# A change to a kernel

A Trainium2 kernel in raw Bass. Each change is traced through the code before it is run; then its result is given, and at the end why.

## The inputs

From the reference program:

~~~python
kernel_name = 'mk_prb_d1_jaxref_r8_a0e742'
~~~

The reference program's inputs, by name, type and shape:

~~~text
L0_attn_X: float32 [8, 256, 128]
L0_attn_W_q: float32 [128, 128]
L0_attn_W_k: float32 [128, 128]
L0_attn_W_v: float32 [128, 128]
L0_attn_b_q: float32 [128]
L0_attn_b_k: float32 [128]
L0_attn_b_v: float32 [128]
L0_ffn_Wqkv: float32 [6, 128, 3072]
L0_ffn_q_scale: float32 [6, 64]
L0_ffn_k_scale: float32 [6, 64]
L0_ffn_Wo: float32 [6, 1024, 128]
L0_ffn_ln_g: float32 [6, 128]
L0_ffn_ln_b: float32 [6, 128]
L0_ffn_W1: float32 [6, 128, 682]
L0_ffn_b1: float32 [6, 682]
L0_ffn_W2: float32 [6, 341, 128]
L0_ffn_b2: float32 [6, 128]
~~~

## The kernel

This version passes the check below. Parts that the changes do not touch are left out, as marked.

~~~python
from contextlib import ExitStack
import concourse.bass as bass
import numpy as np
from concourse import mybir
F32 = mybir.dt.float32
F32R = mybir.dt.float32r
BF16 = mybir.dt.bfloat16
ALU = mybir.AluOpType
ACT = mybir.ActivationFunctionType
AX = mybir.AxisListType
P = 128
SEQS, LEN = 8, 256
TILES = LEN // P
DEPTH, HEADS, DH, WIN = 6, 16, 64, 32
INNER = HEADS * DH
HD = DH // 2
PAIRS = HEADS // 2
HID = int(P * 4 * 2 / 3)
HCH = 3
HLAST = HID - 2 * P
STEPS = DEPTH * SEQS
CH = 512
CHH = CH // DH
QKV = 3 * INNER
WLOADS = 8
MASKED = -1.0e30
FIRST, LAST = 2, STEPS - 2
EPS = 1e-5
def nth(per, n, e):
    value = n * per + e
    if isinstance(value, int):
        return max(0, value)
    assert value.min_val > 0
    return value
def live(n):
    return not isinstance(n, int) or 0 <= n < STEPS
def program(nc, X, Wq, Wk, Wv, bq, bk, bv, Wqkv, q_scale, k_scale, Wo, ln_g, ln_b, W1, b1, W2, b2,
            rot_base, masks, ident_f, out):
    ctx = ExitStack()
    with ctx:
        def sb(name, cols, dt=F32):
            return ctx.enter_context(nc.sbuf_tensor(name, [P, cols], dt))
        def sem(name):
            return ctx.enter_context(nc.semaphore(name))
        ident = sb("ident", P)
        identh = sb("identh", P, BF16)
        identr = sb("identr", P, F32R)
        mask = sb("mask", 2 * 64, BF16)
        maskf = sb("maskf", 2 * 64)
        x_tok = sb("x_tok", SEQS * TILES * P)
        acc = sb("acc", SEQS * TILES * P)
        w_qkv = sb("w_qkv", 2 * QKV)
        w_o = sb("w_o", 2 * PAIRS * P)
        w_1 = sb("w_1", 2 * 2 * HID)
        w_2 = sb("w_2", 2 * HCH * P)
        b_1 = sb("b_1", 2 * 2 * HID)
        gain = sb("gain", DEPTH)
        shift = sb("shift", DEPTH)
        rbase = sb("rbase", 4 * TILES * DH)
        scales = sb("scales", 2 * DEPTH * DH)
        rtab = sb("rtab", DEPTH * 4 * TILES * DH)
        xin = sb("xin", TILES * P)
        xs = sb("xs", LEN)
        sq = sb("sq", 2 * CH)
        t1 = sb("t1", 2 * CH)
        t2 = sb("t2", 2 * CH)
        rot = sb("rot", TILES * 4 * CH)
        n2 = sb("n2", TILES * 2 * HEADS)
        n2c = sb("n2c", TILES * 2 * HEADS)
        rnorm = sb("rnorm", TILES * 2 * HEADS)
        minus_half = sb("minus_half", HEADS)
        eps = sb("eps", TILES)
        qz = sb("qz", PAIRS * 8 * 64)
        kt = sb("kt", PAIRS * (WIN + LEN))
        v = sb("v", TILES * INNER)
        vb = sb("vb", TILES * INNER)
        es = sb("es", 2 * CH)
        m8 = sb("m8", 2 * PAIRS, F32R)
        s8 = sb("s8", 2 * PAIRS)
# ... lines 80 to 84 left out
        stat = sb("stat", TILES * 6)
        mv = sb("mv", TILES * 2)
        ve = sb("ve", TILES)
        rstd = sb("rstd", TILES)
        xn = sb("xn", TILES * P)
        xg = sb("xg", LEN)
        gt = sb("gt", TILES * HID)
        am = sb("am", TILES * HID)
        ht = sb("ht", TILES * HCH * P)
        aw = sb("aw", 3 * P)
        abq = sb("abq", 2)
        abv = sb("abv", P)
        st0 = sb("st0", SEQS * TILES * 6)
        mv0 = sb("mv0", SEQS * TILES * 2)
        ve0 = sb("ve0", SEQS * TILES)
        rs0 = sb("rs0", SEQS * TILES)
        axin = sb("axin", LEN)
        ax = sb("ax", LEN)
        aq = sb("aq", LEN)
        ak = sb("ak", LEN)
        av = sb("av", 2 * LEN)
        am2 = sb("am2", TILES)
        ap_ = sb("ap_", TILES * LEN)
        as2 = sb("as2", TILES)
        ar2 = sb("ar2", TILES)
        apt = sb("apt", TILES * LEN)
        bank = [ctx.enter_context(nc.psum_tensor(f"bank{i}", [P, CH], F32)) for i in range(8)]
        pQ = bank[0:2]
        pT, pS, pP, pO, pF, pG = bank[2:8]
        pH = (pG, pF)
        pV = (pG, pG, pS, pO)
        s_const = sem("s_const")
        s_x = sem("s_x")
        s_w = sem("s_w")
        s_zero = sem("s_zero")
        s_rbase = sem("s_rbase")
        s_xready = sem("s_xready")
        s_xin = sem("s_xin")
        s_xt = sem("s_xt")
        s_xs = sem("s_xs")
        s_qk = sem("s_qk")
        s_vp = sem("s_vp")
        s_sq = sem("s_sq")
        s_t1 = sem("s_t1")
        s_rot = sem("s_rot")
        s_n2 = sem("s_n2")
        s_add = sem("s_add")
        s_n2c = sem("s_n2c")
        s_rn = sem("s_rn")
        s_qsc = sem("s_qsc")
# ... lines 135 to 178 left out
        s_out = sem("s_out")
        def layer(n):
            return n // SEQS
        def par(n):
            return (n // SEQS) % 2
        def tokens(t, n, T, k=1):
            return t[:, bass.ds((n % SEQS) * (TILES * P) + T * P, k * P)]
        def heads(a):
            return a.rearrange("p (h c) -> p h c", c=DH)
        def table(n, kind, T, half=None):
            off = layer(n) * (4 * TILES * DH) + (kind * TILES + T) * DH
            w = DH
            if half is not None:
                off, w = off + half * (DH // 2), DH // 2
            return rtab[:, bass.ds(off, w)].unsqueeze(1).to_broadcast([P, CHH, w])
        def over(a, k, w):
            return a.unsqueeze(2).to_broadcast([P, k, w])
# ... lines 196 to 200 left out
        def some(s):
            return not isinstance(s, int) or 0 <= s < SEQS
        block = ctx.enter_context(nc.Block())
        def chunk_of(i):
            return i * CH, (i if i < 4 else None)
        @block.sync
        def _(sp):
            sp.dma_start(acc[:, :].rearrange("p (s t c) -> p s t c", s=SEQS, t=TILES),
                         X.rearrange("s (t p) c -> p s t c", p=P)).then_inc(s_x, 16)
            for dst, src in ((ident[:, :], ident_f), (maskf[:, :], masks),
                             (rbase[:, :], rot_base),
                             (aw[:, 0:P], Wq), (aw[:, P:2 * P], Wk), (aw[:, 2 * P:3 * P], Wv),
                             (abq[:, 0:1], bq.rearrange("(p a) -> p a", a=1)),
                             (abq[:, 1:2], bk.rearrange("(p a) -> p a", a=1)),
                             (abv[:, :], bv.partition_broadcast(P)),
                             (scales[:, 0:DEPTH * DH], q_scale.rearrange("l c -> (l c)").partition_broadcast(P)),
                             (scales[:, DEPTH * DH:], k_scale.rearrange("l c -> (l c)").partition_broadcast(P)),
                             ):
                sp.dma_start(dst, src).then_inc(s_const, 16)
            for dst, src in ((gain, ln_g), (shift, ln_b)):
                sp.dma_start(dst[:, :], src.rearrange("l c -> c l"), allow_slow_non_contiguous=True)\
                  .then_inc(s_const, 16)
            def weights(l):
                p = l % 2
                sp.dma_start(w_qkv[:, bass.ds(p * QKV, QKV)], Wqkv[bass.ds(l * P, P), :]).then_inc(s_w, 16)
                sp.dma_start(w_o[:, bass.ds(p * PAIRS * P, PAIRS * P)].rearrange("p (a c) -> p a c", a=PAIRS),
                             Wo[bass.ds(l * INNER, INNER), :].rearrange("(a p) c -> p a c", p=P)).then_inc(s_w, 16)
                sp.dma_start(w_1[:, bass.ds(p * 2 * HID, 2 * HID)], W1[bass.ds(l * P, P), :]).then_inc(s_w, 16)
                for j in range(HCH):
                    rows = P if j < 2 else HLAST
                    sp.dma_start(w_2[0:rows, bass.ds(p * HCH * P + j * P, P)],
                                 W2[bass.ds(l * HID + j * P, rows), :]).then_inc(s_w, 16)
                sp.dma_start(w_2[HLAST:HLAST + 1, bass.ds(p * HCH * P + 2 * P, P)], b2[bass.ds(l, 1), :])\
                  .then_inc(s_w, 16)
                sp.dma_start(b_1[:, bass.ds(p * 2 * HID, 2 * HID)],
                             b1[bass.ds(l, 1), :].to_broadcast([P, 2 * HID])).then_inc(s_w, 16)
            weights(0)
            weights(1)
            def copy_v(n):
                sp.wait_ge(s_v, nth(4, n, 3))
                sp.dma_start(vb[WIN:P, 0:INNER], v[0:P - WIN, 0:INNER]).then_inc(s_vb0, 16)
                sp.wait_ge(s_ot, nth(4, n, 0))
                if isinstance(n, int) and n == 0:
                    sp.wait_ge(s_v, 4)
                sp.dma_start(vb[0:WIN, INNER:], v[P - WIN:P, 0:INNER]).then_inc(s_vb1, 16)
                sp.dma_start(vb[WIN:P, INNER:], v[0:P - WIN, INNER:]).then_inc(s_vb1, 16)
            sp.wait_ge(s_zero, 2)
            copy_v(0)
            with sp.Fori(1, SEQS) as n:
                copy_v(n)
            for l in range(1, DEPTH):
                for n in range(l * SEQS, l * SEQS + 3):
                    copy_v(n)
                if l < DEPTH - 1:
                    sp.wait_ge(s_xready, l * SEQS + SEQS)
                    weights(l + 1)
                with sp.Fori(l * SEQS + 3, (l + 1) * SEQS) as n:
                    copy_v(n)
            sp.wait_ge(s_fin, 1)
            sp.dma_start(out.rearrange("s (t p) c -> p s t c", p=P),
                         acc[:, :].rearrange("p (s t c) -> p s t c", s=SEQS, t=TILES)).then_inc(s_out, 16)
            sp.wait_ge(s_out, 16)
        NCONST = 13
        @block.gpsimd
        def _(pool):
            g = nc.gpsimd
            g.memset(minus_half[:, :], -0.5)
            g.memset(eps[:, :], EPS)
            g.memset(qz[:, :], 0.0)
            g.memset(kt[:, :], 0.0)
            g.memset(xs[:, :], 0.0)
            g.memset(xf[:, :], 0.0).then_inc(s_zero, 1)
            pool.wait_ge(s_l0, 2 * SEQS * TILES)
            g.tensor_scalar(ve0[:, :].unsqueeze(2), mv0[:, :].rearrange("p (k a) -> p k a", a=2)[:, :, 1:2],
                            EPS, 1.0, ALU.add, ALU.mult).then_inc(s_l0p, 1)
            pool.wait_ge(s_l0p, 1)
            g.tensor_tensor(rs0[:, :], ve0[:, :], minus_half[:, 0:SEQS * TILES], ALU.pow).then_inc(s_l0p, 1)
            pool.wait_ge(s_const, 16 * NCONST)
            rt = rtab[:, :].rearrange("p (l k t c) -> p l k t c", l=DEPTH, k=4, t=TILES)
            rb = rbase[:, :].rearrange("p (k t c) -> p k t c", k=4, t=TILES)
            sc = scales[:, :].rearrange("p (z l c) -> p z l c", z=2, l=DEPTH)
            for z in range(2):
                for T in range(TILES):
                    g.tensor_tensor(rt[:, :, 2 * z, T, :], sc[:, z],
                                    rb[:, 2 * z, T, :].unsqueeze(1).to_broadcast([P, DEPTH, DH]), ALU.mult)
                    for h in range(2):
                        last = g.tensor_tensor(
                            rt[:, :, 2 * z + 1, T, h * HD:(h + 1) * HD], sc[:, z, :, (1 - h) * HD:(2 - h) * HD],
                            rb[:, 2 * z + 1, T, h * HD:(h + 1) * HD].unsqueeze(1).to_broadcast([P, DEPTH, HD]),
                            ALU.mult)
            last.then_inc(s_rbase, 1)
            def add(n, T, m):
                i = 4 * T + m
                pool.wait_ge(s_rot, nth(8, n, i + 1))
                pool.wait_ge(s_qt, nth(8, n - 1, 4 * T + 4))
                b = (m % 2) * CH
                g.tensor_tensor(rot[:, i * CH:(i + 1) * CH], t1[:, b:b + CH], t2[:, b:b + CH], ALU.add)\
                 .then_inc(s_add, 1)
            def norms(n, T, k):
                w = slice((2 * T + k) * HEADS, (2 * T + k + 1) * HEADS)
                pool.wait_ge(s_n2c, nth(4, n, 2 * T + k + 1))
                if k:
                    pool.wait_ge(s_ksc, nth(4, n - 1, 2 * T + 2))
                g.tensor_tensor(rnorm[:, w], n2c[:, w], minus_half[:, :], ALU.pow).then_inc(s_rn, 1)
            def scale_q(n, T, m):
                pool.wait_ge(s_add, nth(8, n, 4 * T + m + 1))
                pool.wait_ge(s_rn, nth(4, n, 2 * T + 1))
                c = heads(rot[:, (4 * T + m) * CH:(4 * T + m + 1) * CH])
                r = rnorm[:, T * 2 * HEADS + m * CHH:T * 2 * HEADS + (m + 1) * CHH]
                g.tensor_tensor(c, c, over(r, CHH, DH), ALU.mult).then_inc(s_qsc, 1)
            def divide(n, u):
                pool.wait_ge(s_rec, nth(4, n, u + 1))
                e = heads(es[:, (u % 2) * CH:(u % 2 + 1) * CH])
                g.tensor_tensor(e, e, over(r8[:, (u % 2) * PAIRS:(u % 2 + 1) * PAIRS], PAIRS, DH), ALU.mult)\
                 .then_inc(s_p, 1)
            def rstd_(n):
                pool.wait_ge(s_mv, nth(2, n, 2))
                g.tensor_tensor(ve[:, :].unsqueeze(2), mv[:, :].rearrange("p (k a) -> p k a", a=2)[:, :, 1:2],
                                eps[:, :].unsqueeze(2), ALU.add).then_inc(s_ve, 1)
                pool.wait_ge(s_ve, nth(1, n, 1))
                g.tensor_tensor(rstd[:, :], ve[:, :], minus_half[:, 0:TILES], ALU.pow).then_inc(s_rstd, 1)
# ... lines 322 to 363 left out
        def _(act):
            a = nc.scalar
            act.wait_ge(s_const, 16 * NCONST)
            act.wait_ge(s_zero, 2)
            def first_copy_p(s):
                act.wait_ge(s_a["pt"], nth(1, s, 1))
                act.wait_ge(s_a["o"], nth(1, s - 1, 1))
                a.activation(apt[:, :], pP[:, :], ACT.Copy).then_inc(s_a["pte"], 1)
            def first_copy_x(s):
                act.wait_ge(s_a["t"], nth(1, s, 1))
                act.wait_ge(s_a["qkv"], nth(3, s - 1, 3))
                a.activation(ax[:, :], pT[:, 0:LEN], ACT.Copy).then_inc(s_a["x"], 1)
            def first_bias(s):
                act.wait_ge(s_a["qkv"], nth(3, s, 1))
                act.wait_ge(s_a["s"], nth(1, s - 1, 1))
                a.activation(aq[:, :], pQ[0][:, 0:LEN], ACT.Identity, bias=abq[:, 0:1]).then_inc(s_a["q"], 1)
                act.wait_ge(s_a["qkv"], nth(3, s, 2))
                a.activation(ak[:, :], pQ[1][:, 0:LEN], ACT.Identity, bias=abq[:, 1:2]).then_inc(s_a["k"], 1)
            def first_exps(s):
                act.wait_ge(s_a["neg"], nth(1, s, 1))
                act.wait_ge(s_a["pt"], nth(1, s - 1, 1))
                act.wait_ge(s_a["rec"], nth(1, s - 1, 1))
                for T in range(TILES):
                    a.activation(ap_[:, T * LEN:(T + 1) * LEN], pS[:, T * LEN:(T + 1) * LEN], ACT.Exp,
                                 scale=float(P) ** -0.5, bias=am2[:, T:T + 1],
                                 accum_out=as2[:, T:T + 1]).then_inc(s_a["exp"], 1)
            def first_attention(s):
                if some(s - 1):
                    first_copy_p(s - 1)
                if some(s + 1):
                    first_copy_x(s + 1)
                if some(s):
                    first_exps(s)
                if some(s + 1):
                    first_bias(s + 1)
            for s in (-1, 0, 1):
                first_attention(s)
            with act.Fori(2, SEQS - 1) as s:
                first_attention(s)
            for s in (SEQS - 1, SEQS):
                first_attention(s)
            def copy_in(n):
                act.wait_ge(s_xready, nth(1, n, 1))
                act.wait_ge(s_xt, nth(1, n - 1, 1))
                a.activation(xin[:, :], tokens(x_tok, n, 0, TILES), ACT.Copy).then_inc(s_xin, 1)
            def residual(n):
                act.wait_ge(s_mid, nth(2, n, 2))
                a.activation(tokens(x_tok, n, 0, TILES), xm[:, :], ACT.Copy).then_inc(s_res, 1)
            def shifted(n, T):
                act.wait_ge(s_xt, nth(1, n, 1))
                act.wait_ge(s_vp, nth(4, n - 1, 2 * T + 2))
                a.activation(xs[0:64, T * P:(T + 1) * P], pT[0:64, T * P:(T + 1) * P], ACT.Copy).then_inc(s_xs, 1)
                lo = max(1, T * P)
                a.activation(xs[64:P, lo:(T + 1) * P], pT[64:P, lo - 1:(T + 1) * P - 1], ACT.Copy)\
                 .then_inc(s_xs, 1)
            def square(n, T, m):
                i = 4 * T + m
                act.wait_ge(s_qk, nth(8, n, i + 1))
                act.wait_ge(s_n2, nth(8, n, i - 1))
                a.activation(sq[:, (m % 2) * CH:(m % 2 + 1) * CH], pQ[m % 2][:, :], ACT.Square).then_inc(s_sq, 1)
            def copy_v(n, T, c):
                act.wait_ge(s_vp, nth(4, n, 2 * T + c + 1))
                act.wait_ge(s_av, nth(4, n - 1, 2 * T + 1))
                act.wait_ge(s_vb1, nth(32, n - 1, 32))
                if T == 0:
                    act.wait_ge(s_vb0, nth(16, n - 1, 16))
                a.activation(v[:, T * INNER + c * CH:T * INNER + (c + 1) * CH], pV[2 * T + c][:, :], ACT.Copy)\
                 .then_inc(s_v, 1)
            def take_qk(n, T, g):
                act.wait_ge(s_qt, nth(8, n, 4 * T + g + 1))
                act.wait_ge(s_s, nth(4, n - 1, 2 if T == 0 and g < 2 else 4))
                pr = slice(4 * (g % 2), 4 * (g % 2) + 4)
                src = pT[:, :].rearrange("p (a w q) -> p a w q", a=4, w=4)
                if g < 2:
                    for h in range(2):
                        r = slice(64 * h, 64 * h + 64)
                        a.activation(qz5[r, pr, 4 * T:4 * T + 4, h, :], src[r], ACT.Copy).then_inc(s_qte, 1)
                else:
                    a.activation(kt3[:, pr, WIN + T * P:WIN + (T + 1) * P],
                                 pT[:, :].rearrange("p (a t) -> p a t", a=4), ACT.Copy).then_inc(s_qte, 1)
            def exps(n, u):
                act.wait_ge(s_sub, nth(4, n, u + 1))
                act.wait_ge(s_pt, nth(4, n, u - 1))
                a.activation(es[:, (u % 2) * CH:(u % 2 + 1) * CH], pS[:, :], ACT.Exp, scale=8.0)\
                 .then_inc(s_exp, 1)
            def take_p(n, u):
                act.wait_ge(s_pt, nth(4, n, u + 1))
                act.wait_ge(s_av, nth(4, n, u - 1))
                src = pP[:, :].rearrange("p (a s c) -> p a s c", a=4, s=2)
                for odd in range(2):
                    for s in range(2):
                        a.activation(pz4[64 * s:64 * s + 64, u % 2, odd::2, s, :],
                                     src[64 * odd:64 * odd + 64, :, s, :], ACT.Copy).then_inc(s_pte, 1)
            def take_o(n, u):
                T, al = u // 2, 1 - u % 2
                act.wait_ge(s_av, nth(4, n, u + 1))
                act.wait_ge(s_wo, nth(2, n - 1, T + 1))
                a.activation(ot6[:, :, T, :, al, :], pO[:, :].rearrange("p (a s q) -> p a s q", a=PAIRS, s=2),
                             ACT.Copy).then_inc(s_ot, 1)
            def shifted_f(n):
                act.wait_ge(s_f1, nth(1, n, 1))
                a.activation(xf[0:64, :], pF[0:64, 0:LEN], ACT.Copy).then_inc(s_xf, 1)
                a.activation(xf[64:P, 1:LEN], pF[64:P, 0:LEN - 1], ACT.Copy).then_inc(s_xf, 1)
            def gelu(n):
                act.wait_ge(s_gt, nth(2, n, 2))
                a.activation(gt[:, :], gt[:, :], ACT.Gelu).then_inc(s_gg, 1)
            def take_h(n):
                act.wait_ge(s_f5, nth(1, n, 1))
                for T in range(TILES):
                    o = T * HCH * P
                    a.activation(ht[:, o:o + 2 * P], pH[T][:, 0:2 * P], ACT.Copy).then_inc(s_ht, 1)
                    a.activation(ht[0:HLAST, o + 2 * P:o + 3 * P], pH[T][0:HLAST, 2 * P:3 * P], ACT.Copy)\
                     .then_inc(s_ht, 1)
            def iteration(n):
                nx, m = n + 1, n - 1
                if live(n):
                    copy_v(n, 1, 1)
                if live(nx):
                    shifted(nx, 0)
                if live(m):
                    take_p(m, 3)
                if live(nx):
                    shifted(nx, 1)
                    square(nx, 0, 0)
                if live(n):
                    exps(n, 0)
                if live(m):
                    take_o(m, 3)
                if live(m - 1):
                    take_h(m - 1)
                if live(nx):
                    square(nx, 0, 1)
                if live(n):
                    take_p(n, 0)
# ... lines 498 to 549 left out
            for n in range(-1, FIRST):
                iteration(n)
            with act.Fori(FIRST, LAST) as n:
                iteration(n)
            for n in range(LAST, STEPS + 2):
                iteration(n)
        @block.vector
        def _(dve):
            d = nc.vector
            d.memset(vb[:, :], 0.0)
            d.memset(pz[:, :], 0.0)
            d.memset(ht[:, :], 1.0)
            dve.wait_ge(s_const, 16 * NCONST)
            d.tensor_copy(identh[:, :], ident[:, :])
            d.tensor_copy(identr[:, :], ident[:, :])
            d.tensor_copy(mask[:, :], maskf[:, :]).then_inc(s_zero, 1)
            dve.wait_ge(s_x, 16)
            for k in range(SEQS * TILES):
                d.bn_stats(st0[:, k * 6:(k + 1) * 6], acc[:, k * P:(k + 1) * P]).then_inc(s_l0, 1)
            dve.wait_ge(s_l0, SEQS * TILES)
            for k in range(SEQS * TILES):
                d.bn_aggr(mv0[:, k * 2:(k + 1) * 2], st0[:, k * 6:(k + 1) * 6]).then_inc(s_l0, 1)
            dve.wait_ge(s_l0p, 2)
            for s in range(SEQS):
                for k in range(TILES * s, TILES * (s + 1)):
                    last = d.tensor_scalar(x_tok[:, k * P:(k + 1) * P], acc[:, k * P:(k + 1) * P],
                                           mv0[:, 2 * k:2 * k + 1], rs0[:, k:k + 1], ALU.subtract, ALU.mult)
                last.then_inc(s_xready, 1)
            def first_take_in(s):
                dve.wait_ge(s_xready, nth(1, s, 1))
                dve.wait_ge(s_a["t"], nth(1, s - 1, 1))
                d.tensor_copy(axin[:, :], x_tok[:, bass.ds(s * LEN, LEN)]).then_inc(s_a["xin"], 1)
            def first_maxima(s):
                dve.wait_ge(s_a["s"], nth(1, s, 1))
                dve.wait_ge(s_a["exp"], nth(2, s - 1, 2))
                d.tensor_reduce(am2[:, :], pS[:, :].rearrange("p (t k) -> p t k", t=TILES), op=ALU.max, axis=AX.X)\
                 .then_inc(s_a["max"], 1)
                dve.wait_ge(s_a["max"], nth(1, s, 1))
                d.tensor_scalar(am2[:, :], am2[:, :], -float(P) ** -0.5, None, ALU.mult).then_inc(s_a["neg"], 1)
            def first_bias(s):
                dve.wait_ge(s_a["qkv"], nth(3, s, 3))
                dve.wait_ge(s_a["o"], nth(1, s - 2, 1))
                d.tensor_tensor(av[:, bass.ds((s % 2) * LEN, LEN)].rearrange("p (t c) -> p t c", t=TILES),
                                pG[:, 0:LEN].rearrange("p (t c) -> p t c", t=TILES),
                                abv[:, :].unsqueeze(1).to_broadcast([P, TILES, P]), ALU.add).then_inc(s_a["v"], 1)
            def first_add(s):
                dve.wait_ge(s_a["rec"], nth(1, s, 1))
                dve.wait_ge(s_a["o"], nth(1, s, 1))
                for T in range(TILES):
                    o = acc[:, bass.ds(s * LEN + T * P, P)]
                    last = d.scalar_tensor_tensor(out=o, in0=pO[:, T * P:(T + 1) * P], scalar=ar2[:, T:T + 1],
                                                  in1=o, op0=ALU.mult, op1=ALU.add)
                last.then_inc(s_a["done"], 1)
            def first_reciprocals(s):
                dve.wait_ge(s_a["exp"], nth(2, s, 2))
                dve.wait_ge(s_a["done"], nth(1, s - 1, 1))
                d.reciprocal(ar2[:, :], as2[:, :]).then_inc(s_a["rec"], 1)
            def first_attention(s):
                if some(s):
                    first_maxima(s)
                if some(s + 2):
                    first_take_in(s + 2)
                if some(s + 1):
                    first_bias(s + 1)
                if some(s - 1):
                    first_add(s - 1)
                if some(s):
                    first_reciprocals(s)
            for s in (-2, -1, 0, 1):
                first_attention(s)
            with dve.Fori(2, SEQS - 2) as s:
                first_attention(s)
            for s in (SEQS - 2, SEQS - 1, SEQS):
                first_attention(s)
            dve.wait_ge(s_rbase, 1)
            def rotate(n, T, m):
                i, kind, b = 4 * T + m, 2 * (m // 2), (m % 2) * CH
                dve.wait_ge(s_sq, nth(8, n, i + 1))
                dve.wait_ge(s_add, nth(8, n, i - 1))
                src = heads(pQ[m % 2][:, :])
                d.tensor_tensor(heads(t1[:, b:b + CH]), src, table(n, kind, T), ALU.mult).then_inc(s_t1, 1)
                o2 = heads(t2[:, b:b + CH])
                d.tensor_tensor(o2[:, :, 0:HD], src[:, :, HD:], table(n, kind + 1, T, 0), ALU.mult)
                d.tensor_tensor(o2[:, :, HD:], src[:, :, 0:HD], table(n, kind + 1, T, 1), ALU.mult)\
                 .then_inc(s_rot, 1)
                d.tensor_reduce(n2[:, T * 2 * HEADS + m * CHH:T * 2 * HEADS + (m + 1) * CHH],
                                heads(sq[:, b:b + CH]), op=ALU.add, axis=AX.X).then_inc(s_n2, 1)
                if m % 2:
                    c = 2 * T + m // 2
                    w = slice(c * HEADS, (c + 1) * HEADS)
                    dve.wait_ge(s_n2, nth(8, n, i + 1))
                    dve.wait_ge(s_rn, nth(4, n - 1, c + 1))
                    d.tensor_scalar(n2c[:, w], n2[:, w], 1e-24, None, ALU.max).then_inc(s_n2c, 1)
            def scale_k(n, T, m):
                dve.wait_ge(s_add, nth(8, n, 4 * T + m + 1))
                dve.wait_ge(s_rn, nth(4, n, 2 * T + 2))
                c = heads(rot[:, (4 * T + m) * CH:(4 * T + m + 1) * CH])
                r = rnorm[:, T * 2 * HEADS + m * CHH:T * 2 * HEADS + (m + 1) * CHH]
                d.tensor_tensor(c, c, over(r, CHH, DH), ALU.mult).then_inc(s_ksc, 1)
            def maxima(n, u):
                dve.wait_ge(s_s, nth(4, n, u + 1))
                d.tensor_reduce(m8[:, (u % 2) * PAIRS:(u % 2 + 1) * PAIRS], heads(pS[:, :]), op=ALU.max, axis=AX.X,
                                negate=True).then_inc(s_max, 1)
            def sums(n, u):
                dve.wait_ge(s_exp, nth(4, n, u + 1))
                e = heads(es[:, (u % 2) * CH:(u % 2 + 1) * CH])
                s_, r_ = (t[:, (u % 2) * PAIRS:(u % 2 + 1) * PAIRS] for t in (s8, r8))
                d.tensor_reduce(s_, e, op=ALU.add, axis=AX.X).then_inc(s_sum, 1)
                dve.wait_ge(s_sum, nth(4, n, u + 1))
                d.reciprocal(r_, s_).then_inc(s_rec, 1)
            def middle(n, T):
                dve.wait_ge(s_wo, nth(2, n, T + 1))
                dve.wait_ge(s_f1, nth(1, n - 1, 1))
                dve.wait_ge(s_res, nth(1, n - 1, 1))
                d.tensor_tensor(xm[:, T * P:(T + 1) * P], pO[:, 0:P], tokens(x_tok, n, T), ALU.add)\
                 .then_inc(s_mid, 1)
            def stats(n):
                dve.wait_ge(s_f2, nth(1, n, 1))
                for T in range(TILES):
                    d.bn_stats(stat[:, T * 6:(T + 1) * 6], pF[:, T * P:(T + 1) * P]).then_inc(s_st, 1)
                dve.wait_ge(s_zero, 2)
                dve.wait_ge(s_st, nth(2, n, 2))
                for T in range(TILES):
                    d.bn_aggr(mv[:, T * 2:(T + 1) * 2], stat[:, T * 6:(T + 1) * 6]).then_inc(s_mv, 1)
            def normalise(n):
                dve.wait_ge(s_rstd, nth(1, n, 1))
                for T in range(TILES):
                    d.tensor_scalar(xn[:, T * P:(T + 1) * P], pF[:, T * P:(T + 1) * P], mv[:, 2 * T:2 * T + 1],
                                    rstd[:, T:T + 1], ALU.subtract, ALU.mult).then_inc(s_xn, 1)
            def affine(n):
                dve.wait_ge(s_f3, nth(1, n, 1))
                d.tensor_scalar(xg[:, :], pF[:, 0:LEN], gain[:, bass.ds(layer(n), 1)],
                                shift[:, bass.ds(layer(n), 1)], ALU.mult, ALU.add).then_inc(s_xg, 1)
            def bias_gate(n):
                dve.wait_ge(s_f4g, nth(1, n, 1))
                for T in range(TILES):
                    d.tensor_tensor(gt[:, T * HID:(T + 1) * HID], pH[T][:, 0:HID],
                                    b_1[:, bass.ds(par(n) * 2 * HID + HID, HID)], ALU.add).then_inc(s_gt, 1)
            def bias_hidden(n):
                dve.wait_ge(s_f4a, nth(1, n, 1))
                for T in range(TILES):
                    d.tensor_tensor(am[:, T * HID:(T + 1) * HID], pH[T][:, 0:HID],
                                    b_1[:, bass.ds(par(n) * 2 * HID, HID)], ALU.add).then_inc(s_am, 1)
            def gated(n):
                dve.wait_ge(s_gg, nth(1, n, 1))
                dve.wait_ge(s_am, nth(2, n, 2))
                d.tensor_tensor(am[:, :], am[:, :], gt[:, :], ALU.mult).then_inc(s_hm, 1)
            def finish(n):
                dve.wait_ge(s_f6, nth(1, n, 1))
                dve.wait_ge(s_res, nth(1, n, 1))
                for T in range(TILES):
                    o = tokens(x_tok, n, T)
                    last = d.tensor_tensor(o, pH[T][:, 0:P], o, ALU.add)
                last.then_inc(s_xready, 1)
            def iteration(n):
                nx, m = n + 1, n - 1
                if live(n):
                    rotate(n, 1, 3)
                    maxima(n, 0)
                if live(m - 1):
                    gated(m - 1)
                if live(nx):
                    rotate(nx, 0, 0)
                if live(n):
                    sums(n, 0)
                if live(n):
                    scale_k(n, 1, 2)
                if live(nx):
                    rotate(nx, 0, 1)
                if live(n):
                    scale_k(n, 1, 3)
                if live(m):
                    middle(m, 1)
# ... lines 723 to 767 left out
        def _(pe):
            t = nc.tensor
            def mm(o, l, r, start=True, stop=True):
                return t.matmul(o, l, r, start=start, stop=stop, skip_group_check=True)
            pe.wait_ge(s_const, 16 * NCONST)
            pe.wait_ge(s_zero, 2)
            def first_turn_p(s):
                pe.wait_ge(s_a["exp"], nth(2, s, 2))
                pe.wait_ge(s_a["pte"], nth(1, s - 1, 1))
                for k in range(TILES):
                    for T in range(TILES):
                        last = t.transpose(pP[:, (k * TILES + T) * P:(k * TILES + T + 1) * P],
                                           ap_[:, T * LEN + k * P:T * LEN + (k + 1) * P], ident[:, :])
                last.then_inc(s_a["pt"], 1)
            def first_turn_x(s):
                pe.wait_ge(s_a["xin"], nth(1, s, 1))
                pe.wait_ge(s_a["x"], nth(1, s - 1, 1))
                for T in range(TILES):
                    last = t.transpose(pT[:, T * P:(T + 1) * P], axin[:, T * P:(T + 1) * P], ident[:, :])
                last.then_inc(s_a["t"], 1)
            def first_scores(s):
                pe.wait_ge(s_a["q"], nth(1, s, 1))
                pe.wait_ge(s_a["k"], nth(1, s, 1))
                pe.wait_ge(s_a["exp"], nth(2, s - 1, 2))
                for T in range(TILES):
                    last = mm(pS[:, T * LEN:(T + 1) * LEN], aq[:, T * P:(T + 1) * P], ak[:, :])
                last.then_inc(s_a["s"], 1)
            def first_values(s):
                pe.wait_ge(s_a["pte"], nth(1, s, 1))
                pe.wait_ge(s_a["v"], nth(1, s, 1))
                pe.wait_ge(s_a["done"], nth(1, s - 1, 1))
                for T in range(TILES):
                    for k in range(TILES):
                        last = mm(pO[:, T * P:(T + 1) * P], apt[:, (k * TILES + T) * P:(k * TILES + T + 1) * P],
                                  av[:, bass.ds((s % 2) * LEN + k * P, P)], start=k == 0, stop=k == TILES - 1)
                last.then_inc(s_a["o"], 1)
            def first_project(s):
# ... lines 805 to 807 left out
                pe.wait_ge(s_a["v"], nth(1, s - 1, 1))
                mm(pQ[0][:, 0:LEN], aw[:, 0:P], ax[:, :]).then_inc(s_a["qkv"], 1)
                mm(pQ[1][:, 0:LEN], aw[:, P:2 * P], ax[:, :]).then_inc(s_a["qkv"], 1)
                for T in range(TILES):
                    last = mm(pG[:, T * P:(T + 1) * P], ax[:, T * P:(T + 1) * P], aw[:, 2 * P:3 * P])
                last.then_inc(s_a["qkv"], 1)
            def first_attention(s):
                if some(s - 1):
                    first_turn_p(s - 1)
                if some(s + 1):
                    first_turn_x(s + 1)
                if some(s):
                    first_scores(s)
                if some(s + 1):
                    first_project(s + 1)
                if some(s - 1):
                    first_values(s - 1)
            for s in (-1, 0, 1):
                first_attention(s)
            with pe.Fori(2, SEQS - 1) as s:
                first_attention(s)
            for s in (SEQS - 1, SEQS):
                first_attention(s)
            pe.wait_ge(s_a["done"], SEQS)
            pe.wait_ge(s_w, 2 * 16 * WLOADS)
            def take_in(n):
                pe.wait_ge(s_xin, nth(1, n, 1))
                pe.wait_ge(s_qte, nth(12, n - 1, 6))
                for T in range(TILES):
                    last = t.transpose(pT[:, T * P:(T + 1) * P], xin[:, T * P:(T + 1) * P], ident[:, :])
                last.then_inc(s_xt, 1)
            def project(n, T, i):
                pe.wait_ge(s_xs, nth(4, n, 2 * T + 2))
                if i == 0 and T == 0:
                    pe.wait_ge(s_w, layer(n) * (16 * WLOADS) + 16 * WLOADS)
                pe.wait_ge(s_rot, nth(8, n, 4 * T + i - 1))
                mm(pQ[i % 2][:, :], xs[:, T * P:(T + 1) * P], w_qkv[:, bass.ds(par(n) * QKV + i * CH, CH)])\
                    .then_inc(s_qk, 1)
            def project_v(n, T, c):
                pe.wait_ge(s_xs, nth(4, n, 2 * T + 2))
                if T == 0 and c == 0:
                    pe.wait_ge(s_xready, nth(1, n - 3, SEQS + 1))
                elif T == 0:
                    pe.wait_ge(s_v, nth(4, n, 1))
                elif c == 0:
                    pe.wait_ge(s_exp, nth(4, n - 1, 4))
                else:
                    pe.wait_ge(s_ot, nth(4, n - 1, 3))
                mm(pV[2 * T + c][:, :], xs[:, T * P:(T + 1) * P],
                   w_qkv[:, bass.ds(par(n) * QKV + 2 * INNER + c * CH, CH)]).then_inc(s_vp, 1)
            def turn_qk(n, T, g):
                if g < 2:
                    pe.wait_ge(s_qsc, nth(4, n, 2 * T + g + 1))
                else:
                    pe.wait_ge(s_ksc, nth(4, n, 2 * T + g - 1))
                if g == 0 and T == 0:
                    pe.wait_ge(s_qte, nth(12, n - 1, 12))
                elif g == 0:
                    pe.wait_ge(s_qte, nth(12, n, 6))
                    if live(n + 1):
                        pe.wait_ge(s_xs, nth(4, n + 1, 4))
                else:
                    pe.wait_ge(s_qte, nth(12, n, 6 * T + (2 * g if g < 3 else 5)))
                for k in range(4):
                    last = t.transpose(pT[:, k * P:(k + 1) * P],
                                       rot[:, (4 * T + g) * CH + k * P:(4 * T + g) * CH + (k + 1) * P], ident[:, :])
                last.then_inc(s_qt, 1)
            def scores(n, u):
                T, al = u // 2, 1 - u % 2
                pe.wait_ge(s_qte, nth(12, n, 6 * T + 6))
                if u == 0:
                    pe.wait_ge(s_v, nth(4, n, 3))
                else:
                    pe.wait_ge(s_exp, nth(4, n, u))
                first = int(T == 0 and al == 0)
                mm(pS[:, :], identh[:, :],
                   mask[:, first * 64:first * 64 + 64].unsqueeze(1).to_broadcast([P, PAIRS, 64]),
                   stop=False)
                for pair in range(PAIRS):
                    for s in range(2):
                        w = 4 * T + al + 2 * s
                        last = mm(pS[64 * s:64 * s + 64, pair * 64:pair * 64 + 64],
                                  qz[:, (pair * 8 + w) * 64:(pair * 8 + w) * 64 + 64],
                                  kt3[:, pair, WIN * w:WIN * w + 64], start=False, stop=pair == PAIRS - 1)
                last.then_inc(s_s, 1)
            def less_max(n, u):
                pe.wait_ge(s_max, nth(4, n, u + 1))
                mm(pS[:, :], identr[:, :], over(m8[:, (u % 2) * PAIRS:(u % 2 + 1) * PAIRS], PAIRS, 64), start=False)\
                    .then_inc(s_sub, 1)
            def turn_p(n, u):
                pe.wait_ge(s_p, nth(4, n, u + 1))
                pe.wait_ge(s_pte, nth(16, n, 4 * u))
                for k in range(4):
                    c = (u % 2) * CH + k * P
                    last = t.transpose(pP[:, k * P:(k + 1) * P], es[:, c:c + P], ident[:, :])
                last.then_inc(s_pt, 1)
            def values(n, u):
                T, al = u // 2, 1 - u % 2
                pe.wait_ge(s_pte, nth(16, n, 4 * u + 4))
                if al:
                    pe.wait_ge(s_v, nth(4, n, 2 * T + 2))
                elif T:
                    pe.wait_ge(s_vb1, nth(32, n, 32))
                else:
                    pe.wait_ge(s_vb0, nth(16, n, 16))
                if u < 3:
                    pe.wait_ge(s_ot, nth(4, n, u))
                elif live(n + 1):
                    pe.wait_ge(s_v, nth(4, n + 1, 4))
                else:
                    pe.wait_ge(s_ot, nth(4, n, 3))
                if al:
                    pe.wait_ge(s_mid, nth(2, n, T))
                src = v if al else vb
                for h in range(HEADS):
                    pair, hh = h // 2, h % 2
                    last = mm(pO[64 * hh:64 * hh + 64, pair * 64:pair * 64 + 64],
                              src[:, T * INNER + h * DH:T * INNER + (h + 1) * DH],
                              pz5[:, u % 2, pair, :, hh, :])
                last.then_inc(s_av, 1)
            def project_out(n, T):
                pe.wait_ge(s_ot, nth(4, n, 2 * T + 2))
                for pair in range(PAIRS):
                    last = mm(pO[:, 0:P], ot[:, pair * LEN + T * P:pair * LEN + (T + 1) * P],
                              w_o[:, bass.ds(par(n) * (PAIRS * P) + pair * P, P)],
                              start=pair == 0, stop=pair == PAIRS - 1)
                last.then_inc(s_wo, 1)
            def turn_to_pF(src, signal):
                for T in range(TILES):
                    last = t.transpose(pF[:, T * P:(T + 1) * P], src[:, T * P:(T + 1) * P], ident[:, :])
                last.then_inc(signal, 1)
            def turn_mid(n):
                pe.wait_ge(s_mid, nth(2, n, 2))
                pe.wait_ge(s_xready, nth(1, n - 1, SEQS + 1))
                turn_to_pF(xm, s_f1)
            def turn_shifted(n):
                pe.wait_ge(s_xf, nth(2, n, 2))
                turn_to_pF(xf, s_f2)
            def turn_normal(n):
                pe.wait_ge(s_xn, nth(2, n, 2))
                turn_to_pF(xn, s_f3)
            def hidden(n, half):
# ... lines 950 to 955 left out
                for T in range(TILES):
                    last = mm(pH[T][:, 0:HID], xg[:, T * P:(T + 1) * P],
                              w_1[:, bass.ds(par(n) * 2 * HID + half * HID, HID)])
                last.then_inc(s_f4g if half else s_f4a, 1)
            def turn_h(n):
                pe.wait_ge(s_hm, nth(1, n, 1))
                for T in range(TILES):
                    for j in range(HCH):
                        w = P if j < 2 else HLAST
                        c = T * HID + j * P
                        last = t.transpose(pH[T][0:w, j * P:(j + 1) * P], am[:, c:c + w], ident[:, :])
                last.then_inc(s_f5, 1)
            def down(n):
                pe.wait_ge(s_ht, nth(4, n, 4))
                for T in range(TILES):
                    for j in range(HCH):
                        k = P if j < 2 else HLAST + 1
                        c = (T * HCH + j) * P
                        last = mm(pH[T][:, 0:P], ht[0:k, c:c + P],
                                  w_2[0:k, bass.ds(par(n) * (HCH * P) + j * P, P)], start=j == 0, stop=j == HCH - 1)
                last.then_inc(s_f6, 1)
# ... lines 977 to 1087 left out
_INS = ["X", "W_q", "W_k", "W_v", "b_q", "b_k", "b_v"]
_FFN = ["Wqkv", "q_scale", "k_scale", "Wo", "ln_g", "ln_b", "W1", "b1", "W2", "b2"]
_FLAT = {"Wqkv": (DEPTH * P, QKV), "Wo": (DEPTH * INNER, P), "W1": (DEPTH * P, 2 * HID), "W2": (DEPTH * HID, P)}
def kernel(**inputs):
# ... lines 1092 to 1102 left out
    args = [nc.dram_tensor(n, a.shape, mybir.dt.from_np(a.dtype), kind="ExternalInput").ap()
            for n, a in arrays.items()]
    out = nc.dram_tensor("out", (SEQS, LEN, P), F32, kind="ExternalOutput").ap()
# ... lines 1106 to 1109 left out
~~~

## The check

Each version is built for the chip and then run in the instruction-level simulator with its race detector on. The run must end, and the outputs must be finite and agree with the reference within bounds. A version can fail by a data race, a semaphore race, a deadlock, NaN or inf, wrong values, a read of memory that it has not written, or a refusal by the build. The simulator fills memory that was never written with NaN and refuses most reads of bytes that still belong to an earlier tile. The race detector takes semaphore waits and drains, with what follows from them, as order. Queue order serves between TensorE's matmuls and transposes, except in the row-tile case below; on another engine it does not order a compute instruction's write after an earlier compute instruction's read, whatever the distance. It also counts as data races, when nothing orders them, two engines on one PSUM bank and 32-partition quadrant, reads included; two matmuls from different row tiles of one tiling mode into one bank and quadrant; and two Pool instructions in which different Q7 cores both read or both write the same 16 partitions, the cores being counted from each operand's start partition. A wait on an engine's compute instruction covers its earlier compute instructions. Most reads of SBUF or PSUM bytes last written under another tensor's name are refused, padding included.

## Change 1, to the kernel above

~~~diff
--- before.py
+++ after.py
@@ -22,7 +22,8 @@
 CH = 512
 CHH = CH // DH
 QKV = 3 * INNER
-WLOADS = 8
+WLOADS = 7
+WCH = QKV // CH
 MASKED = -1.0e30
 FIRST, LAST = 2, STEPS - 2
 EPS = 1e-5
@@ -49,7 +50,9 @@
         maskf = sb("maskf", 2 * 64)
         x_tok = sb("x_tok", SEQS * TILES * P)
         acc = sb("acc", SEQS * TILES * P)
-        w_qkv = sb("w_qkv", 2 * QKV)
+        w_new = sb("w_new", QKV)
+        w_hi = sb("w_hi", QKV, F32R)
+        w_lo = sb("w_lo", QKV, F32R)
         w_o = sb("w_o", 2 * PAIRS * P)
         w_1 = sb("w_1", 2 * 2 * HID)
         w_2 = sb("w_2", 2 * HCH * P)
@@ -60,7 +63,8 @@
         scales = sb("scales", 2 * DEPTH * DH)
         rtab = sb("rtab", DEPTH * 4 * TILES * DH)
         xin = sb("xin", TILES * P)
-        xs = sb("xs", LEN)
+        x_hi = sb("x_hi", LEN, F32R)
+        x_lo = sb("x_lo", LEN, F32R)
         sq = sb("sq", 2 * CH)
         t1 = sb("t1", 2 * CH)
         t2 = sb("t2", 2 * CH)
@@ -91,23 +95,28 @@
         gt = sb("gt", TILES * HID)
         am = sb("am", TILES * HID)
         ht = sb("ht", TILES * HCH * P)
-        aw = sb("aw", 3 * P)
+        place = 0
+        def early(cols):
+            nonlocal place
+            place += cols
+            return rot[:, place - cols:place]
+        aw = early(3 * P)
+        abv = early(P)
+        axin = early(LEN)
+        ax = early(LEN)
+        aq = early(LEN)
+        ak = early(LEN)
+        av = early(2 * LEN)
+        ap_ = early(TILES * LEN)
+        apt = early(TILES * LEN)
         abq = sb("abq", 2)
-        abv = sb("abv", P)
         st0 = sb("st0", SEQS * TILES * 6)
         mv0 = sb("mv0", SEQS * TILES * 2)
         ve0 = sb("ve0", SEQS * TILES)
         rs0 = sb("rs0", SEQS * TILES)
-        axin = sb("axin", LEN)
-        ax = sb("ax", LEN)
-        aq = sb("aq", LEN)
-        ak = sb("ak", LEN)
-        av = sb("av", 2 * LEN)
         am2 = sb("am2", TILES)
-        ap_ = sb("ap_", TILES * LEN)
         as2 = sb("as2", TILES)
         ar2 = sb("ar2", TILES)
-        apt = sb("apt", TILES * LEN)
         bank = [ctx.enter_context(nc.psum_tensor(f"bank{i}", [P, CH], F32)) for i in range(8)]
         pQ = bank[0:2]
         pT, pS, pP, pO, pF, pG = bank[2:8]
@@ -115,6 +124,9 @@
         pV = (pG, pG, pS, pO)
         s_const = sem("s_const")
         s_x = sem("s_x")
+        s_wq = sem("s_wq")
+        s_wh = sem("s_wh")
+        s_wl = sem("s_wl")
         s_w = sem("s_w")
         s_zero = sem("s_zero")
         s_rbase = sem("s_rbase")
@@ -122,6 +134,7 @@
         s_xin = sem("s_xin")
         s_xt = sem("s_xt")
         s_xs = sem("s_xs")
+        s_xl = sem("s_xl")
         s_qk = sem("s_qk")
         s_vp = sem("s_vp")
         s_sq = sem("s_sq")
@@ -222,7 +235,6 @@
                   .then_inc(s_const, 16)
             def weights(l):
                 p = l % 2
-                sp.dma_start(w_qkv[:, bass.ds(p * QKV, QKV)], Wqkv[bass.ds(l * P, P), :]).then_inc(s_w, 16)
                 sp.dma_start(w_o[:, bass.ds(p * PAIRS * P, PAIRS * P)].rearrange("p (a c) -> p a c", a=PAIRS),
                              Wo[bass.ds(l * INNER, INNER), :].rearrange("(a p) c -> p a c", p=P)).then_inc(s_w, 16)
                 sp.dma_start(w_1[:, bass.ds(p * 2 * HID, 2 * HID)], W1[bass.ds(l * P, P), :]).then_inc(s_w, 16)
@@ -234,8 +246,13 @@
                   .then_inc(s_w, 16)
                 sp.dma_start(b_1[:, bass.ds(p * 2 * HID, 2 * HID)],
                              b1[bass.ds(l, 1), :].to_broadcast([P, 2 * HID])).then_inc(s_w, 16)
+            def qkv_weights(l):
+                sp.wait_ge(s_wl, nth(WCH, l - 1, WCH))
+                sp.dma_start(w_new[:, :], Wqkv[l * P:(l + 1) * P, :]).then_inc(s_wq, 16)
+            qkv_weights(0)
             weights(0)
             weights(1)
+            qkv_weights(1)
             def copy_v(n):
                 sp.wait_ge(s_v, nth(4, n, 3))
                 sp.dma_start(vb[WIN:P, 0:INNER], v[0:P - WIN, 0:INNER]).then_inc(s_vb0, 16)
@@ -254,6 +271,7 @@
                 if l < DEPTH - 1:
                     sp.wait_ge(s_xready, l * SEQS + SEQS)
                     weights(l + 1)
+                    qkv_weights(l + 1)
                 with sp.Fori(l * SEQS + 3, (l + 1) * SEQS) as n:
                     copy_v(n)
             sp.wait_ge(s_fin, 1)
@@ -268,7 +286,6 @@
             g.memset(eps[:, :], EPS)
             g.memset(qz[:, :], 0.0)
             g.memset(kt[:, :], 0.0)
-            g.memset(xs[:, :], 0.0)
             g.memset(xf[:, :], 0.0).then_inc(s_zero, 1)
             pool.wait_ge(s_l0, 2 * SEQS * TILES)
             g.tensor_scalar(ve0[:, :].unsqueeze(2), mv0[:, :].rearrange("p (k a) -> p k a", a=2)[:, :, 1:2],
@@ -409,12 +426,27 @@
             def residual(n):
                 act.wait_ge(s_mid, nth(2, n, 2))
                 a.activation(tokens(x_tok, n, 0, TILES), xm[:, :], ACT.Copy).then_inc(s_res, 1)
+            def split_hi(n, chunks):
+                def body():
+                    act.wait_ge(s_wq, layer(n) * 16 + 16)
+                    if 0 in chunks:
+                        act.wait_ge(s_qk, nth(8, n - 1, 8))
+                    else:
+                        act.wait_ge(s_vp, nth(4, n - 1, 4))
+                    for c in chunks:
+                        a.activation(w_hi[:, c * CH:(c + 1) * CH], w_new[:, c * CH:(c + 1) * CH], ACT.Copy)\
+                         .then_inc(s_wh, 1)
+                if not isinstance(n, int):
+                    with act.If(n % SEQS == 0):
+                        body()
+                elif n % SEQS == 0:
+                    body()
             def shifted(n, T):
                 act.wait_ge(s_xt, nth(1, n, 1))
                 act.wait_ge(s_vp, nth(4, n - 1, 2 * T + 2))
-                a.activation(xs[0:64, T * P:(T + 1) * P], pT[0:64, T * P:(T + 1) * P], ACT.Copy).then_inc(s_xs, 1)
+                a.activation(x_hi[0:64, T * P:(T + 1) * P], pT[0:64, T * P:(T + 1) * P], ACT.Copy).then_inc(s_xs, 1)
                 lo = max(1, T * P)
-                a.activation(xs[64:P, lo:(T + 1) * P], pT[64:P, lo - 1:(T + 1) * P - 1], ACT.Copy)\
+                a.activation(x_hi[64:P, lo:(T + 1) * P], pT[64:P, lo - 1:(T + 1) * P - 1], ACT.Copy)\
                  .then_inc(s_xs, 1)
             def square(n, T, m):
                 i = 4 * T + m
@@ -484,7 +516,9 @@
                     take_p(m, 3)
                 if live(nx):
                     shifted(nx, 1)
+                    split_hi(nx, (0, 1, 2, 3))
                     square(nx, 0, 0)
+                    split_hi(nx, (4, 5))
                 if live(n):
                     exps(n, 0)
                 if live(m):
@@ -562,6 +596,8 @@
             dve.wait_ge(s_const, 16 * NCONST)
             d.tensor_copy(identh[:, :], ident[:, :])
             d.tensor_copy(identr[:, :], ident[:, :])
+            d.tensor_scalar(x_hi[:, 0:1], ident[:, 0:1], 0.0, None, ALU.mult)
+            d.tensor_scalar(x_lo[:, 0:1], ident[:, 0:1], 0.0, None, ALU.mult)
             d.tensor_copy(mask[:, :], maskf[:, :]).then_inc(s_zero, 1)
             dve.wait_ge(s_x, 16)
             for k in range(SEQS * TILES):
@@ -622,6 +658,25 @@
             for s in (SEQS - 2, SEQS - 1, SEQS):
                 first_attention(s)
             dve.wait_ge(s_rbase, 1)
+            def split_lo(n, chunks):
+                def body():
+                    for c in chunks:
+                        dve.wait_ge(s_zero, 2)
+                        dve.wait_ge(s_wh, layer(n) * WCH + c + 1)
+                        w = slice(c * CH, (c + 1) * CH)
+                        d.tensor_tensor(w_lo[:, w], w_new[:, w], w_hi[:, w].bitcast(F32), ALU.subtract)\
+                         .then_inc(s_wl, 1)
+                if not isinstance(n, int):
+                    with dve.If(n % SEQS == 0):
+                        body()
+                elif n % SEQS == 0:
+                    body()
+            def rest(n):
+                dve.wait_ge(s_xs, nth(4, n, 4))
+                d.tensor_tensor(x_lo[0:64, :], pT[0:64, 0:LEN], x_hi[0:64, :].bitcast(F32), ALU.subtract)\
+                 .then_inc(s_xl, 1)
+                d.tensor_tensor(x_lo[64:P, 1:LEN], pT[64:P, 0:LEN - 1], x_hi[64:P, 1:LEN].bitcast(F32),
+                                ALU.subtract).then_inc(s_xl, 1)
             def rotate(n, T, m):
                 i, kind, b = 4 * T + m, 2 * (m // 2), (m % 2) * CH
                 dve.wait_ge(s_sq, nth(8, n, i + 1))
@@ -709,7 +764,10 @@
                 if live(m - 1):
                     gated(m - 1)
                 if live(nx):
+                    rest(nx)
+                    split_lo(nx, (0, 1, 2, 3))
                     rotate(nx, 0, 0)
+                    split_lo(nx, (4, 5))
                 if live(n):
                     sums(n, 0)
                 if live(n):
@@ -836,15 +894,21 @@
                 for T in range(TILES):
                     last = t.transpose(pT[:, T * P:(T + 1) * P], xin[:, T * P:(T + 1) * P], ident[:, :])
                 last.then_inc(s_xt, 1)
+            def product(o, T, c):
+                x, w = slice(T * P, (T + 1) * P), slice(c * CH, (c + 1) * CH)
+                mm(o[:, :], x_hi[:, x], w_hi[:, w], stop=False)
+                mm(o[:, :], x_hi[:, x], w_lo[:, w], start=False, stop=False)
+                return mm(o[:, :], x_lo[:, x], w_hi[:, w], start=False)
             def project(n, T, i):
-                pe.wait_ge(s_xs, nth(4, n, 2 * T + 2))
-                if i == 0 and T == 0:
-                    pe.wait_ge(s_w, layer(n) * (16 * WLOADS) + 16 * WLOADS)
+                pe.wait_ge(s_xl, nth(2, n, 2))
+                if T == 0:
+                    pe.wait_ge(s_wl, layer(n) * WCH + i + 1)
                 pe.wait_ge(s_rot, nth(8, n, 4 * T + i - 1))
-                mm(pQ[i % 2][:, :], xs[:, T * P:(T + 1) * P], w_qkv[:, bass.ds(par(n) * QKV + i * CH, CH)])\
-                    .then_inc(s_qk, 1)
+                product(pQ[i % 2], T, i).then_inc(s_qk, 1)
             def project_v(n, T, c):
-                pe.wait_ge(s_xs, nth(4, n, 2 * T + 2))
+                pe.wait_ge(s_xl, nth(2, n, 2))
+                if T == 0:
+                    pe.wait_ge(s_wl, layer(n) * WCH + 4 + c + 1)
                 if T == 0 and c == 0:
                     pe.wait_ge(s_xready, nth(1, n - 3, SEQS + 1))
                 elif T == 0:
@@ -853,8 +917,7 @@
                     pe.wait_ge(s_exp, nth(4, n - 1, 4))
                 else:
                     pe.wait_ge(s_ot, nth(4, n - 1, 3))
-                mm(pV[2 * T + c][:, :], xs[:, T * P:(T + 1) * P],
-                   w_qkv[:, bass.ds(par(n) * QKV + 2 * INNER + c * CH, CH)]).then_inc(s_vp, 1)
+                product(pV[2 * T + c], T, 4 + c).then_inc(s_vp, 1)
             def turn_qk(n, T, g):
                 if g < 2:
                     pe.wait_ge(s_qsc, nth(4, n, 2 * T + g + 1))
@@ -865,7 +928,7 @@
                 elif g == 0:
                     pe.wait_ge(s_qte, nth(12, n, 6))
                     if live(n + 1):
-                        pe.wait_ge(s_xs, nth(4, n + 1, 4))
+                        pe.wait_ge(s_xl, nth(2, n + 1, 2))
                 else:
                     pe.wait_ge(s_qte, nth(12, n, 6 * T + (2 * g if g < 3 else 5)))
                 for k in range(4):
@@ -926,6 +989,8 @@
                               pz5[:, u % 2, pair, :, hh, :])
                 last.then_inc(s_av, 1)
             def project_out(n, T):
+                if T == 0:
+                    pe.wait_ge(s_w, layer(n) * (16 * WLOADS) + 16 * WLOADS)
                 pe.wait_ge(s_ot, nth(4, n, 2 * T + 2))
                 for pair in range(PAIRS):
                     last = mm(pO[:, 0:P], ot[:, pair * LEN + T * P:pair * LEN + (T + 1) * P],
~~~

### Trace

1. The diff in order.
 - Constants: `WLOADS` 8 to 7, `WCH` = 3072/512 = 6.
 - `w_qkv` is replaced by `w_new` (F32) and `w_hi`, `w_lo` (F32R), all QKV wide.
 - `xs` is replaced by `x_hi`, `x_lo` (F32R).
 - Nine first-phase buffers become slices of `rot`.
 - New semaphores `s_wq`, `s_wh`, `s_wl`, `s_xl`.
 - SP: the QKV load moves from `weights` to `qkv_weights`.
 - Pool: the `xs` memset goes.
 - ACT: `split_hi`; `shifted` writes `x_hi`.
 - DVE: column-0 zeros, `split_lo`, `rest`.
 - PE: `product` with three matmuls; waits on `s_xl`, `s_wl`; `turn_qk` waits `s_xl`; the `s_w` wait moves to `project_out`.

2. Count: `weights` now holds w_o, w_1, three w_2, b2 and b_1, which is 7. PE's entry wait is 2·16·7 = 224, and `weights(0)`, `weights(1)` precede the blocking `qkv_weights(1)` on SP, so it is reachable. Layer 2 waits 336 in `project_out(16, 0)`. Could `weights(3)` fill that count? SP issues it after `copy_v(18)`, which waits `s_ot` 72, i.e. `take_o(17,3)`; that waits `s_wo` 34, so `project_out(16,1)`, after the 336 wait, has run. No mixing.

3. Space: +12,288 B for weights, +1,024 B for x, −3,072·4 = −12,288 B for the early buffers. Net growth is 1 KiB; with hidden lines the total cannot be formed exactly.

4. Early slices: 384+128+256·4+512·3 = 3072 columns, inside `rot`'s 4096. All are written and read under the name `rot`. When does Pool first overwrite them? `add(0,0,0)` waits `s_rot` 1, from DVE's `rotate`, which follows `first_add(7)` with its wait on `s_a["o"]` 8. That increment is PE's last `first_values`, covering PE's reads of `apt`, `av`, `ax`, `aq`, `ak`, `aw`, `axin` and `ap_`. DVE's reads of `abv` are earlier on DVE and covered by `s_rot`. ACT's writes into these slices were waited on by PE before it read them. Ordered.

5. `s_wq`: `qkv_weights(0)` waits 0; layer 1 waits `s_wl` 6; layer 2 waits 12. One load is in flight at a time, so `layer(n)*16+16` is met by one set only. The wait on `s_wl` covers DVE's reads of `w_new`, and ACT's too, as each `split_lo` chunk waits `s_wh`. SP stalls before `copy_v(0)` until `s_wl` 6. Does ACT or DVE need `copy_v` for that? In iteration −1 ACT does `shifted(0)`, chunks 0–3, `square(0,0,0)`, chunks 4–5; DVE does `rest(0)`, chunks 0–3, `rotate(0,0,0)`, chunks 4–5. PE needs `s_xl` 2 and `s_wl` 1 for `project(0,0,0)`. None of these visible waits is on `vb`.

6. Trips of `split_hi`: static nx = 0,1,2; dynamic nx = 3..46 takes the branch at 8, 16, 24, 32, 40; static 47. At nx = 8, chunks 0–3 wait `s_qk` nth(8,7,8) = 64, so all Q/K products of n = 7 have read `w_hi` and `w_lo`. Chunks 4–5 wait `s_vp` 32, so all V products are done. `w_lo` chunk c is written after `s_wh` 6+c+1, hence after the same wait by ACT. DVE's old reads of `w_hi` precede `s_wl`, which PE waited on. `project` waits 6+i+1 and `project_v` 6+4+c+1: chunk i and chunk 4+c exactly. T = 1 products follow T = 0 waits on PE.

7. `x_hi` bytes: ACT fills partitions 0–63 wholly, and 64–127 from column 1. Who writes `x_hi[64:128, 0]`? DVE's `tensor_scalar(x_hi[:, 0:1], ident...)`, before the `s_zero` increment, covers it; likewise for `x_lo`. ACT and PE wait `s_zero` 2, which still has one Pool and one DVE increment. `rest`'s rewrite of `x_lo[0:64, 0]` comes after `s_xs`, from ACT, which had waited `s_zero`, so the two DVE writes are ordered by more than queue order.

8. Reuse: `shifted(n,T)` waits `s_vp` of n−1. For T = 1 this is the last V product; PE had waited `s_xl` of n−1, so DVE's reads of `x_hi` are over. For T = 0 the same `s_xl` wait precedes the product counted. `rest(n)` waits `s_xs` 4n+4, which implies `s_vp` 4n, so V reads of `x_lo` are done. Q/K reads lie earlier on PE only if issued before `project_v(·,T,1)`; that order is left out.

9. Bank pT: `rest` is a new DVE reader. ACT's four reads finish first, by `s_xs`. The next PE write after `take_in(nx)` is `turn_qk(n,1,0)`, which now waits `s_xl` nth(2,n+1,2). At n = −1 the first `turn_qk(0,0,0)` depends on `s_qsc`, thus on a projection that waited `s_xl` 2. ACT's following `take_qk` waits `s_qt`. No shared access of the bank remains.

10. Legality: `rest` has one PSUM and one SBUF input at equal start partitions 0 or 64; SBUF outputs. `product` uses F32R on both sides, as `less_max` does, with 512 columns, start on the first matmul only and the increment on the third. Hi·hi + hi·lo + lo·hi drops only lo·lo, a second-order term. The rounding of an F32R write is what makes lo nonzero; the Trainium skill does not say how it rounds.

11. Deadlock question: `project(nx,0,0)` and `turn_qk(n,1,0)` now need DVE's `rest(nx)`, behind `maxima(n,0)`, so PE must issue `scores(n,0)` first; they also need both `shifted` calls, with ACT's `take_p(m,3)` between, so `turn_p(m,3)` must come first. PE's iteration order is left out. The printed queues fit that order: DVE has `maxima(n,0)` ahead of `rotate(nx,0,0)`, and ACT has `take_p(m,3)` ahead of `square(nx,0,0)`. `project_v(nx,0,0)` must also follow `project(nx,0,0)`, as chunk 4 is made after `rotate(nx,0,0)`. No printed line contradicts it.

12. Weighing: no race or missing write appears on the printed lines. The riskiest new access is DVE's read of pT in `rest`, closed by `pe.wait_ge(s_xl, nth(2, n + 1, 2))` in `turn_qk`. What remains is a possible hang from the unseen PE order and lesser doubts about rounding and the runtime branch. A pass is expected.

Verdict before the run: it passes the check (chance of passing: 73 in 100).

### Result

The version passed the check.

## Why change 1 passed

A near version failed with a data race:

~~~text
PsumBankConflict: PSUM bank conflict (core 0): DVE READ(bank2) and the earlier Activation READ(bank2) both use PSUM bank 2, partitions 0-31, and nothing orders them: the earlier instruction is Activation instruction #52 and engine DVE is only synchronized with Activation instructions through #51.
Prior Instruction I-782 : ACT Activation wait:S[s_vp]>=0 out=[dt.float32r@x_hi_set+128:[[256, 64], [1, 128]]] in=[dt.float32@bank2_set+128:[[512, 64], [1, 128]], 0, 1, 0] func=ActivationFunctionType.Copy  update:S[s_xs]++1
[cut]
~~~

From that version to this one:

~~~diff
--- before.py
+++ after.py
@@ -672,12 +672,10 @@
                 elif n % SEQS == 0:
                     body()
-            def rest(n, T):
-                dve.wait_ge(s_xs, nth(4, n, 2 * T + 2))
-                w = slice(T * P, (T + 1) * P)
-                d.tensor_tensor(x_lo[0:64, w], pT[0:64, w], x_hi[0:64, w].bitcast(F32), ALU.subtract)\
+            def rest(n):
+                dve.wait_ge(s_xs, nth(4, n, 4))
+                d.tensor_tensor(x_lo[0:64, :], pT[0:64, 0:LEN], x_hi[0:64, :].bitcast(F32), ALU.subtract)\
                  .then_inc(s_xl, 1)
-                lo = max(1, T * P)
-                d.tensor_tensor(x_lo[64:P, lo:(T + 1) * P], pT[64:P, lo - 1:(T + 1) * P - 1],
-                                x_hi[64:P, lo:(T + 1) * P].bitcast(F32), ALU.subtract).then_inc(s_xl, 1)
+                d.tensor_tensor(x_lo[64:P, 1:LEN], pT[64:P, 0:LEN - 1], x_hi[64:P, 1:LEN].bitcast(F32),
+                                ALU.subtract).then_inc(s_xl, 1)
             def rotate(n, T, m):
                 i, kind, b = 4 * T + m, 2 * (m // 2), (m % 2) * CH
@@ -767,6 +765,5 @@
                     gated(m - 1)
                 if live(nx):
-                    rest(nx, 0)
-                    rest(nx, 1)
+                    rest(nx)
                     split_lo(nx, (0, 1, 2, 3))
                     rotate(nx, 0, 0)
@@ -904,5 +901,5 @@
                 return mm(o[:, :], x_lo[:, x], w_hi[:, w], start=False)
             def project(n, T, i):
-                pe.wait_ge(s_xl, nth(4, n, 2 * T + 2))
+                pe.wait_ge(s_xl, nth(2, n, 2))
                 if T == 0:
                     pe.wait_ge(s_wl, layer(n) * WCH + i + 1)
@@ -910,5 +907,5 @@
                 product(pQ[i % 2], T, i).then_inc(s_qk, 1)
             def project_v(n, T, c):
-                pe.wait_ge(s_xl, nth(4, n, 2 * T + 2))
+                pe.wait_ge(s_xl, nth(2, n, 2))
                 if T == 0:
                     pe.wait_ge(s_wl, layer(n) * WCH + 4 + c + 1)
@@ -932,5 +929,5 @@
                     pe.wait_ge(s_qte, nth(12, n, 6))
                     if live(n + 1):
-                        pe.wait_ge(s_xl, nth(4, n + 1, 4))
+                        pe.wait_ge(s_xl, nth(2, n + 1, 2))
                 else:
                     pe.wait_ge(s_qte, nth(12, n, 6 * T + (2 * g if g < 3 else 5)))
~~~

The riskiest new access is `rest`, which makes DVE a second reader of `pT` (bank 2) beside ACT's `shifted`. `shifted` reads that bank in four instructions per n, two for T = 0 and two for T = 1, each incrementing `s_xs`. `dve.wait_ge(s_xs, nth(4, n, 4))` holds both DVE subtractions until all four are done.

In the near version `rest(n, T)` waited only `nth(4, n, 2 * T + 2)`. For T = 0 that is 4n+2, so DVE could read columns of T = 0 while ACT's T = 1 copies were still reading the same bank. The message fits: the prior instruction is an ACT Copy into `x_hi` at +128, partitions 0–63, source `bank2` at +128, that is the first copy of `shifted(n, 1)`; DVE was synchronised only through the ACT instruction before it. The DVE instruction itself is cut; likely it is the first subtraction of `rest(0, 0)`. Disjoint columns do not help.

The rule, stated by the message and by the Trainium skill's PSUM page, is that two engines on one bank and quadrant need order, reads against reads included.

On the far side, `pe.wait_ge(s_xl, nth(2, n + 1, 2))` keeps PE's next write to `pT` behind both DVE reads.

The trace in hindsight. The forecast was right. Step 9 decided it: ACT's four reads finish first by `s_xs`, and `turn_qk` waits for `s_xl`. Step 12 named that access as the riskiest, but gave only the `turn_qk` line as its closing line; the near run shows that the 4n+4 wait in `rest` is the other half. Steps 8 and 11 rested on the left-out PE order, step 3 on a total it could not form, and step 10 left F32R rounding open. The pass settles the order, the space and the runtime branch for this run of the check, and accuracy within its bounds; how a chip rounds F32R stays not run.

To carry over. When a change adds a second engine reading a PSUM bank, check that every access the first engine makes to that bank and quadrant in the phase, not only to the columns the new reader consumes, is ordered against it, by its own wait or by one of the first engine's, and that the bank's next writer waits for the new reader.
